# A change to a kernel

A Trainium2 kernel in raw Bass. Each change is traced through the code before it is run; then its result is given, and at the end why.

## The inputs

From the reference program:

~~~python
kernel_name = 'mk_flamingo_gated_d4_seqx_r8_6dfb48'
~~~

The reference program's inputs, by name, type and shape:

~~~text
x: float32 [4, 512, 128]
ctx_1024: float32 [4, 77, 128]
mask_Bx1xSxS2_if1: int32 [4, 1, 512, 77]
mask_BxS2_bk0: bool [4, 77]
g_xattn: float32 [4]
g_ffn: float32 [4]
L0_xattn_qkv_w: float32 [384, 128]
L0_xattn_qkv_b: float32 [384]
L0_xattn_sa_out_w: float32 [128, 128]
L0_xattn_sa_out_b: float32 [128]
L0_xattn_in_proj_w: float32 [384, 128]
L0_xattn_in_proj_b: float32 [384]
L0_xattn_mha_out_w: float32 [128, 128]
L0_xattn_mha_out_b: float32 [128]
L0_xattn_lin1_w: float32 [512, 128]
L0_xattn_lin1_b: float32 [512]
L0_xattn_lin2_w: float32 [128, 512]
L0_xattn_lin2_b: float32 [128]
L0_xattn_ln1_g: float32 [128]
L0_xattn_ln1_b: float32 [128]
L0_xattn_ln2_g: float32 [128]
L0_xattn_ln2_b: float32 [128]
L0_xattn_ln3_g: float32 [128]
L0_xattn_ln3_b: float32 [128]
L0_ffn_gate_w: float32 [16, 128]
L0_ffn_gate_b: float32 [16]
L0_ffn_We1: float32 [16, 128, 64]
L0_ffn_be1: float32 [16, 64]
L0_ffn_We2: float32 [16, 64, 128]
L0_ffn_be2: float32 [16, 128]
L0_ffn_We3: float32 [16, 128, 64]
L0_ffn_be3: float32 [16, 64]
L0_ffn_ws1: float32 [128, 128]
L0_ffn_bs1: float32 [128]
L0_ffn_ws2: float32 [128, 128]
L0_ffn_bs2: float32 [128]
L0_ffn_ws3: float32 [128, 128]
L0_ffn_bs3: float32 [128]
L1_xattn_Wv: float32 [8, 8]
L1_xattn_Wk: float32 [8, 8]
L1_xattn_Wq: float32 [8, 8]
L1_xattn_Wo: float32 [128, 128]
L1_xattn_bo: float32 [128]
L1_ffn_gate_w: float32 [8, 128]
L1_ffn_gate_b: float32 [8]
L1_ffn_W1: float32 [8, 128, 512]
L1_ffn_b1: float32 [8, 512]
L1_ffn_W2: float32 [8, 512, 128]
L1_ffn_b2: float32 [8, 128]
L2_xattn_ln_x_w: float32 [128]
L2_xattn_ln_x_b: float32 [128]
L2_xattn_ln_l_w: float32 [128]
L2_xattn_ln_l_b: float32 [128]
L2_xattn_Wq: float32 [128, 512]
L2_xattn_Wkv: float32 [128, 1024]
L2_xattn_q_scale: float32 [64]
L2_xattn_k_scale: float32 [64]
L2_xattn_Wo: float32 [512, 128]
L2_xattn_ln_o_w: float32 [128]
L2_xattn_ln_o_b: float32 [128]
L2_ffn_gate_w: float32 [8, 128]
L2_ffn_expert_bias: float32 [8]
L2_ffn_w1: float32 [8, 128, 352]
L2_ffn_w2: float32 [8, 352, 128]
L2_ffn_w3: float32 [8, 128, 352]
L3_xattn_Wq1: float32 [128, 128]
L3_xattn_Wk1: float32 [128, 128]
L3_xattn_Wv1: float32 [128, 128]
L3_xattn_Wq2: float32 [128, 128]
L3_xattn_Wk2: float32 [128, 128]
L3_xattn_Wv2: float32 [128, 128]
L3_xattn_fc1_w: float32 [128, 128]
L3_xattn_fc1_b: float32 [128]
L3_xattn_fc2_w: float32 [128, 128]
L3_xattn_fc2_b: float32 [128]
L3_xattn_ln1_g: float32 [128]
L3_xattn_ln1_b: float32 [128]
L3_xattn_ln2_g: float32 [128]
L3_xattn_ln2_b: float32 [128]
L3_xattn_ln3_g: float32 [128]
L3_xattn_ln3_b: float32 [128]
L3_ffn_W_fc: float32 [512, 128]
L3_ffn_b_fc: float32 [512]
L3_ffn_A_fc: float32 [16, 128]
L3_ffn_B_fc: float32 [512, 16]
L3_ffn_W_proj: float32 [128, 512]
L3_ffn_b_proj: float32 [128]
L3_ffn_A_proj: float32 [16, 512]
L3_ffn_B_proj: float32 [128, 16]
~~~

## The kernel

This version passes the check below. Parts that the changes do not touch are left out, as marked.

~~~python
from contextlib import ExitStack
import concourse.bass as bass
from concourse import mybir
F32 = mybir.dt.float32
I32 = mybir.dt.int32
U8 = mybir.dt.uint8
ALU = mybir.AluOpType
ACT = mybir.ActivationFunctionType
AX = mybir.AxisListType
P = 128
B, T, S2 = 4, 512, 77
NT = T // P
J = 2
# ... lines 14 to 33 left out
NORMS = ["l0_in", "l0_1", "l0_2", "l0_3", "l0_moe", "l1_in", "l1_moe", "l2_in", "l2_lat", "l2_out", "l2_moe",
# ... lines 35 to 47 left out
def flamingo_kernel(nc, x, ctx_t, ctx_k, attn_mask, key_mask, gates, blocks, cols, rows, consts, pair_sel, gate16, be2, l1_gate, l2_gate, We1, We2, We3, W1, W2, w1, w2, w3,
                    A_fc, B_fc, A_proj, B_proj, out):
    with ExitStack() as ctx:
# ... lines 51 to 54 left out
        psum = ctx.enter_context(nc.psum_tensor("psum", [P, 8, 512], F32))
        def bank(j, k):
            return psum[:, 4 * j + k, :]
# ... lines 58 to 105 left out
        used = [0]
        def take(n, rows_=P):
            a = arena[0:rows_, used[0]:used[0] + n]
            used[0] += n
            assert used[0] <= 15104, used[0]
            return a
# ... lines 112 to 122 left out
        cleared = sem("cleared")
        setup_done = sem("setup_done")
        setup_pe = sem("setup_pe")
        setup_act = sem("setup_act")
        setup_pool = sem("setup_pool")
        per_pass = []
        def psem(name):
            per_pass.append(sem(name))
            return per_pass[-1]
        norm_in = psem("norm_in")
        norm_var = psem("norm_var")
        norm_rstd = psem("norm_rstd")
        norm_xn = psem("norm_xn")
        norm_out = psem("norm_out")
        norm_T = psem("norm_T")
        norm = Order(*NORMS)
        class Chain:
            def __init__(self, eng, s):
                self.eng, self.s, self.n = eng, s, 0
            def tag(self, ins):
                ins.then_inc(self.s, 1)
                self.n += 1
            def settle(self):
                if self.n:
                    self.eng.wait_ge(self.s, self.n)
            def link(self, ins):
                self.tag(ins)
                self.settle()
        def pe_turn(pe, src, dst):
            for t in range(NT):
                last = nc.tensor.transpose(dst[:, t * P:(t + 1) * P], src[:, t * P:(t + 1) * P], ident)
            return last
        def pe_norm_in(pe, name, j, src):
            pe_turn(pe, src, bank(j, 3)).then_inc(norm_in, 1)
        def pe_norm_out(pe, name, j):
            pe.wait_ge(norm_xn, norm(name, j))
            pe_turn(pe, XN[j][:, :, :].rearrange("p t f -> p (t f)"), bank(j, 2)).then_inc(norm_out, 1)
        def dve_norm(dve, ch, name):
            for j in range(J):
                dve.wait_ge(norm_in, norm(name, j))
                for t in range(NT):
                    ch.tag(nc.vector.bn_stats(stats[j][:, t, :], bank(j, 3)[:, t * P:(t + 1) * P]))
                ch.settle()
                for t in range(NT):
                    ch.tag(nc.vector.bn_aggr(mv[j][:, t, :], stats[j][:, t, :]))
                ch.settle()
                nc.vector.tensor_scalar(var[j][:, :], mv[j][:, :, 1], EPS, None, ALU.add).then_inc(norm_var, 1)
            for j in range(J):
                dve.wait_ge(norm_rstd, norm(name, j))
                for t in range(NT):
                    last = nc.vector.tensor_scalar(XN[j][:, t, :], bank(j, 3)[:, t * P:(t + 1) * P],
                                                   mv[j][:, t, 0:1], rstd[j][:, t:t + 1],
                                                   ALU.subtract, ALU.mult)
                last.then_inc(norm_xn, 1)
        def pool_norm(pool, name):
            for j in range(J):
                pool.wait_ge(norm_var, norm(name, j))
                nc.gpsimd.tensor_tensor(rstd[j][:, :], var[j][:, :], half_sb[:, 0:NT], ALU.pow)\
                    .then_inc(norm_rstd, 1)
        def act_norm(act, name, dst, g=None, b=None):
            for j in range(J):
                act.wait_ge(norm_out, norm(name, j))
                if g is None:
                    ins = nc.scalar.activation(dst[j][:, :], bank(j, 2), ACT.Identity)
                else:
                    ins = nc.scalar.activation(dst[j][:, :], bank(j, 2), ACT.Identity, bias=col(b), scale=col(g))
                ins.then_inc(norm_T, 1)
        def first_max(ch, src, oh, mx, first, n):
            wide = [P, NT, n]
            ch.link(nc.vector.tensor_reduce(mx, src, AX.X, ALU.max))
            ch.link(nc.vector.tensor_tensor(oh, src, mx.unsqueeze(2).to_broadcast(wide), ALU.is_equal))
            ch.link(nc.vector.tensor_tensor(oh, oh, first.unsqueeze(1).to_broadcast(wide), ALU.mult))
            ch.link(nc.vector.tensor_reduce(mx, oh, AX.X, ALU.max))
            ch.link(nc.vector.tensor_tensor(oh, oh, mx.unsqueeze(2).to_broadcast(wide), ALU.is_equal))
        att_scores = psem("att_scores")
        att_centred = psem("att_centred")
        att_exps = psem("att_exps")
        att_inv = psem("att_inv")
        att_normed = psem("att_normed")
        att_turned = psem("att_turned")
# ... lines 203 to 208 stand in the diff
                            for s in range(2)]}
        att_base = {"l0": 0, "l1": len(att_units["l0"])}
        used[0] = 0
        weights = [take(HU * S2) for _ in range(3)]
        weights_t = [take(HU * 2 * P, S2).rearrange("p (h q) -> p h q", q=2 * P) for _ in range(2)]
        k_heads = [take(2 * HU * S2) for _ in range(J)]
        v_heads = [take(16 * (P + 8), S2) for _ in range(J)]
        k_feat = [take(S2) for _ in range(J)]
        row_max = [take(HU) for _ in range(3)]
        row_sum = [take(HU) for _ in range(3)]
        row_inv = [take(HU) for _ in range(3)]
        blocked = [sb(f"blocked{j}", [P, NT * S2])[:, :] for j in range(J)]
        mask_in = [m.bitcast(I32) for m in blocked]
        def head_values(j, hd):
            n = P // hd
            return v_heads[j][:, 0:n * P].rearrange("p (h n) -> p h n", n=P)
        def head_blocks(j, hd):
            n = P // hd
            return v_heads[j][:, 0:n * (P + hd)].rearrange("p (h n) -> p h n", n=P + hd)[:, :, 0:hd]
        def score_banks(u):
            return psum[:, 2 * (u % 2):2 * (u % 2) + 2, 0:4 * S2].rearrange("p b (h s) -> p b h s", s=S2)
        def by_bank(w):
            return w.rearrange("p (b h s) -> p b h s", b=2, s=S2)
        def by_head(w):
            return w.rearrange("p (h s) -> p h s", s=S2)
        def att_pe(pe, layer, Q):
            units, base = att_units[layer], att_base[layer]
            hd, halves = (16, 1) if layer == "l0" else (8, 2)
            def scores(n):
                j, t, half = units[n]
                u = base + n
                if n >= 2:
                    pe.wait_ge(att_centred, u - 1)
                for q in range(2):
                    h = half * HU + 4 * q
                    last = nc.tensor.matmul(psum[:, 2 * (u % 2) + q, 0:4 * S2], Q[j][:, t * P:(t + 1) * P],
                                            k_heads[j][:, h * S2:(h + 4) * S2], start=True, stop=True)
                last.then_inc(att_scores, 1)
            def turn(n):
                u = base + n
                pe.wait_ge(att_normed, u + 1)
                if n >= 1:
                    pe.wait_ge(att_moved, u)
                for h in range(HU):
                    last = nc.tensor.transpose(psum[0:S2, 4 + h // 4, (h % 4) * P:(h % 4 + 1) * P],
                                               weights[u % 3][:, h * S2:(h + 1) * S2], ident)
                last.then_inc(att_turned, 1)
            def outputs_of(g, part):
                j, t, half = units[2 * g]
                pe.wait_ge(att_moved, base + 2 * g + 2)
                for h in range(part * HU // 2, (part + 1) * HU // 2):
                    nh = half * HU + h
                    last = nc.tensor.matmul(psum[:, 6 + j, t * P:(t + 2) * P], head_values(j, hd)[:, nh, :],
                                            weights_t[g % 2][:, h, :], start=(nh == 0), stop=(nh == halves * HU - 1))
                last.then_inc(att_pv, 1)
            scores(0)
            scores(1)
            for n in range(len(units)):
# ... lines 267 to 272 stand in the diff
                outputs_of(len(units) // 2 - 1, part)
        def att_act(act, layer, scale):
            units, base = att_units[layer], att_base[layer]
            def exps(n):
                u = base + n
                act.wait_ge(att_centred, u + 1)
                nc.scalar.activation(weights[u % 3], weights[u % 3], ACT.Exp, scale=scale).then_inc(att_exps, 1)
            exps(0)
            exps(1)
            for n in range(len(units)):
                u, g, s = base + n, n // 2, n % 2
                act.wait_ge(att_turned, u + 1)
                if g >= 2:
                    act.wait_ge(att_pv, base + 2 * g - 2)
                nc.scalar.activation(weights_t[g % 2][:, :, s * P:(s + 1) * P].rearrange("p (b h) q -> p b h q", b=2),
                                     psum[0:S2, 4:6, :].rearrange("p b (h q) -> p b h q", q=P),
                                     ACT.Copy).then_inc(att_moved, 1)
                if n + 2 < len(units):
                    exps(n + 2)
        def att_dve(dve, ch, layer):
            units, base = att_units[layer], att_base[layer]
            def centre(n):
                j, t, half = units[n]
                u = base + n
                w, m = weights[u % 3], row_max[u % 3]
                s = score_banks(u)
                dve.wait_ge(att_scores, u + 1)
                if n >= 3:
                    dve.wait_ge(att_turned, u - 2)
                if layer == "l1":
                    block = blocked[j][:, t * S2:(t + 1) * S2].unsqueeze(1).unsqueeze(1).to_broadcast([P, 2, 4, S2])
                    ch.link(nc.vector.tensor_tensor(by_bank(w), s, block, ALU.add))
                    s = by_bank(w)
                ch.link(nc.vector.tensor_reduce(m.rearrange("p (b h) -> p b h", b=2), s, AX.X, ALU.max))
                nc.vector.tensor_tensor(by_bank(w), s, m.rearrange("p (b h) -> p b h", b=2).unsqueeze(3)
                                        .to_broadcast([P, 2, 4, S2]), ALU.subtract).then_inc(att_centred, 1)
            centre(0)
            centre(1)
            for n in range(len(units)):
                u = base + n
                dve.wait_ge(att_exps, u + 1)
                ch.link(nc.vector.tensor_reduce(row_sum[u % 3], by_head(weights[u % 3]), AX.X, ALU.add))
                if n >= 3:
                    dve.wait_ge(att_normed, u - 2)
                nc.vector.reciprocal(row_inv[u % 3], row_sum[u % 3]).then_inc(att_inv, 1)
                if n + 2 < len(units):
                    centre(n + 2)
        def att_pool(pool, layer):
            for u in range(att_base[layer], att_base[layer] + len(att_units[layer])):
                pool.wait_ge(att_inv, u + 1)
                w = by_head(weights[u % 3])
                nc.gpsimd.tensor_tensor(w, w, row_inv[u % 3].unsqueeze(2).to_broadcast([P, HU, S2]), ALU.mult)\
                    .then_inc(att_normed, 1)
        def att_halves(layer):
            return att_base[layer] + len(att_units[layer])
        x_new = psem("x_new")
        x_blk = Order("l0_attn", "l0_moe", "l1_attn", "l1_moe", "l2_attn", "l2_moe", "l3_attn", "l3_ffn")
        l0_prod = psem("l0_prod")
        l0_p = Order("kv", "v", "sa", "q", "mo", "up", "down")
        l0_act = psem("l0_act")
        l0_a = Order("k", "v", "q", "ca", "up", "y")
        l0_dve = psem("l0_dve")
        l0_d = Order("r1", "kv", "r2", "r3")
        used[0] = 0
        hidden = [take(4 * T) for _ in range(J)]
        def l0_attn_pe(pe):
            for j in range(J):
                pe_norm_in(pe, "l0_in", j, XT[j][:, :])
            for j in range(J):
                nc.tensor.matmul(bank(j, 0)[:, 0:S2], blk("l0_k"), ctxT[j][:, :], start=True, stop=True)
                nc.tensor.matmul(bank(j, 1)[0:S2, 0:P], ctxT[j][:, :], blk("l0_mv"), start=True, stop=True)\
                    .then_inc(l0_prod, 1)
            for j in range(J):
                pe_norm_out(pe, "l0_in", j)
            for j in range(J):
                pe.wait_ge(norm_T, norm("l0_in", j))
                nc.tensor.matmul(bank(j, 3), blk("l0_v"), FA[j][:, :], start=True, stop=True).then_inc(l0_prod, 1)
            for j in range(J):
                pe.wait_ge(l0_act, l0_a("v", j))
                nc.tensor.matmul(bank(j, 2), blk("l0_sa"), FB[j][:, :], start=True, stop=True).then_inc(l0_prod, 1)
            for j in range(J):
                pe.wait_ge(l0_dve, l0_d("r1", j))
                pe_norm_in(pe, "l0_1", j, FC[j][:, :])
            for j in range(J):
                pe_norm_out(pe, "l0_1", j)
            for j in range(J):
                pe.wait_ge(norm_T, norm("l0_1", j))
                nc.tensor.matmul(bank(j, 3), blk("l0_q"), FA[j][:, :], start=True, stop=True).then_inc(l0_prod, 1)
            pe.wait_ge(l0_act, l0_a("q", J - 1))
            pe.wait_ge(l0_dve, l0_d("kv", J - 1))
            att_pe(pe, "l0", FB)
            for j in range(J):
                pe.wait_ge(l0_act, l0_a("ca", j))
                nc.tensor.matmul(bank(j, 2), blk("l0_mo"), FC[j][:, :], start=True, stop=True).then_inc(l0_prod, 1)
            for j in range(J):
                pe.wait_ge(l0_dve, l0_d("r2", j))
                pe_norm_in(pe, "l0_2", j, FB[j][:, :])
            for j in range(J):
                pe_norm_out(pe, "l0_2", j)
            for j in range(J):
                pe.wait_ge(norm_T, norm("l0_2", j))
                for c in range(4):
                    last = nc.tensor.matmul(bank(j, c), blk(f"l0_up{c}"), FA[j][:, :], start=True, stop=True)
                last.then_inc(l0_prod, 1)
            for j in range(J):
                pe.wait_ge(l0_act, l0_a("up", j))
                for c in range(4):
                    last = nc.tensor.matmul(bank(j, 0), blk(f"l0_down{c}"), hidden[j][:, c * T:(c + 1) * T],
                                            start=(c == 0), stop=(c == 3))
                last.then_inc(l0_prod, 1)
            for j in range(J):
                pe.wait_ge(l0_dve, l0_d("r3", j))
                pe_norm_in(pe, "l0_3", j, FB[j][:, :])
            for j in range(J):
                pe_norm_out(pe, "l0_3", j)
        def l0_attn_act(act):
            for j in range(J):
                act.wait_ge(l0_prod, l0_p("kv", j))
                nc.scalar.activation(k_feat[j], bank(j, 0)[:, 0:S2], ACT.Identity, bias=col("l0_bk"))\
                    .then_inc(l0_act, 1)
            act_norm(act, "l0_in", FA)
            for j in range(J):
                act.wait_ge(l0_prod, l0_p("v", j))
                nc.scalar.activation(FB[j][:, :], bank(j, 3), ACT.Identity, bias=col("l0_bv")).then_inc(l0_act, 1)
            act_norm(act, "l0_1", FA, "ln1_g", "ln1_b")
            for j in range(J):
                act.wait_ge(l0_prod, l0_p("q", j))
                nc.scalar.activation(FB[j][:, :], bank(j, 3), ACT.Identity, bias=col("l0_bq")).then_inc(l0_act, 1)
            att_act(act, "l0", 0.25)
            for j in range(J):
                act.wait_ge(att_pv, att_halves("l0"))
                nc.scalar.activation(FC[j][:, :], psum[:, 6 + j, :], ACT.Identity, bias=col("l0_bmv")).then_inc(l0_act, 1)
            act_norm(act, "l0_2", FA, "ln2_g", "ln2_b")
            for j in range(J):
                act.wait_ge(l0_prod, l0_p("up", j))
                for c in range(4):
                    last = nc.scalar.activation(hidden[j][:, c * T:(c + 1) * T], bank(j, c), ACT.Relu,
                                                bias=col(f"l0_bup{c}"))
                last.then_inc(l0_act, 1)
            act_norm(act, "l0_3", FA, "ln3_g", "ln3_b")
        def l0_attn_dve(dve, ch):
            dve_norm(dve, ch, "l0_in")
            for j in range(J):
                dve.wait_ge(l0_prod, l0_p("sa", j))
                nc.vector.scalar_tensor_tensor(FC[j][:, :], bank(j, 2), col("l0_bo"), FA[j][:, :],
# ... lines 418 to 429 stand in the diff
                dve.wait_ge(l0_prod, l0_p("mo", j))
                nc.vector.scalar_tensor_tensor(FB[j][:, :], bank(j, 2), col("l0_bmo"), FA[j][:, :],
                                               ALU.add, ALU.add).then_inc(l0_dve, 1)
            dve_norm(dve, ch, "l0_2")
            for j in range(J):
                dve.wait_ge(l0_prod, l0_p("down", j))
                nc.vector.scalar_tensor_tensor(FB[j][:, :], bank(j, 0), col("l0_bdown"), FA[j][:, :],
                                               ALU.add, ALU.add).then_inc(l0_dve, 1)
            dve_norm(dve, ch, "l0_3")
            for j in range(J):
                dve.wait_ge(norm_T, norm("l0_3", j))
                nc.vector.scalar_tensor_tensor(XT[j][:, :], FA[j][:, :], tg_sb[:, 0:1], XT[j][:, :],
                                               ALU.mult, ALU.add).then_inc(x_new, 1)
        def l0_attn_pool(pool):
            pool_norm(pool, "l0_in")
            for j in range(J):
                last = nc.gpsimd.memset(v_heads[j], 0.0)
            last.then_inc(att_zeros, 1)
            pool_norm(pool, "l0_1")
            att_pool(pool, "l0")
            pool_norm(pool, "l0_2")
            pool_norm(pool, "l0_3")
        route_e = psem("route_e")
        route_x = psem("route_x")
        route = Order("l0", "l1", "l2")
        logit = [sb(f"logit{j}", [P, NT, 16]) for j in range(J)]
        score = [sb(f"score{j}", [P, NT, 16]) for j in range(J)]
        chosen = [sb(f"chosen{j}", [P, 2, NT, 16]) for j in range(J)]
        combine = [sb(f"combine{j}", [P, NT, 16]) for j in range(J)]
        route_max = [sb(f"route_max{j}", [P, NT]) for j in range(J)]
        def route_exp(act, name):
            for j in range(J):
                act.wait_ge(route_e, route(name, j))
                n = 16 if name == "l0" else 8
                nc.scalar.activation(logit[j][:, :, 0:n], logit[j][:, :, 0:n], ACT.Exp).then_inc(route_x, 1)
        def route_centre(ch, name, j, logits, n, bias=None):
            l, wide = logit[j][:, :, 0:n], [P, NT, n]
            if bias is not None:
                ch.link(nc.vector.tensor_tensor(l, logits, bias.unsqueeze(1).to_broadcast(wide), ALU.add))
                logits = l
            ch.link(nc.vector.tensor_reduce(route_max[j][:, :], logits, AX.X, ALU.max))
            nc.vector.tensor_tensor(l, logits, route_max[j][:, :].unsqueeze(2).to_broadcast(wide), ALU.subtract)\
                .then_inc(route_e, 1)
        def route_softmax(dve, ch, name, j, n):
            l, wide = logit[j][:, :, 0:n], [P, NT, n]
            dve.wait_ge(route_x, route(name, j))
            ch.link(nc.vector.tensor_reduce(route_max[j][:, :], l, AX.X, ALU.add))
            ch.link(nc.vector.reciprocal(route_max[j][:, :], route_max[j][:, :]))
            ch.link(nc.vector.tensor_tensor(l, l, route_max[j][:, :].unsqueeze(2).to_broadcast(wide), ALU.mult))
        def choose_two(ch, j, src, n, first):
            a, b = chosen[j][:, 0, :, 0:n], chosen[j][:, 1, :, 0:n]
            first_max(ch, src, a, route_max[j][:, :], first, n)
            ch.link(nc.vector.scalar_tensor_tensor(src, a, 2 * LOW, src, ALU.mult, ALU.add))
            first_max(ch, src, b, route_max[j][:, :], first, n)
        def pe_logits(pe, dst, xT, gate, n):
            for t in range(NT):
                last = nc.tensor.matmul(dst[:, t * n:(t + 1) * n], xT[:, t * P:(t + 1) * P], gate,
                                        start=True, stop=True)
            return last
        def pe_turn_combine(pe, dst, j, n):
            for t in range(NT):
                last = nc.tensor.transpose(dst[0:n, t * P:(t + 1) * P], combine[j][:, t, 0:n], ident)
            return last
        used[0] = 0
        combine_t = [take(T, 16) for _ in range(J)]
        m0_gate = [take(T) for _ in range(J)]
        m0_mid = [take(T) for _ in range(J)]
        m0_hid = [take(T) for _ in range(J)]
        m0_lin = [take(T) for _ in range(J)]
        L0_EARLY = 8
        m0_early = [take(T) for _ in range(L0_EARLY)]
        pair_sums = [take(16 * 6) for _ in range(J)]
        group_sc = [take(16) for _ in range(J)]
        group_a = [take(16) for _ in range(J)]
        group_b = [take(16) for _ in range(J)]
        PAIRS = 8
        l0m_prod = psem("l0m_prod")
        l0m_p = Order("gate", "turn", "y")
        l0m_route = psem("l0m_route")
        l0m_ct = psem("l0m_ct")
# ... lines 510 to 519 left out
        def l0_moe_pe(pe):
            for j in range(J):
                pe.wait_ge(x_new, x_blk("l0_attn", j))
                pe_norm_in(pe, "l0_moe", j, XT[j][:, :])
            for j in range(J):
                pe_norm_out(pe, "l0_moe", j)
            pe.wait_ge(loaded_l0_moe, 16 * len(L0_MOE_LOADS))
            for j in range(J):
                pe.wait_ge(norm_T, norm("l0_moe", j))
# ... lines 529 to 553 left out
                if u >= L0_EARLY:
                    last = products(p, j)
                last.then_inc(l0m_front, 1)
            def back(u):
                p, j = l0m_units[u]
                pe.wait_ge(l0m_hid, u + 1)
                nc.tensor.matmul(bank(j, 3), we2_sb[:, p, :], m0_hid[j], start=False, stop=(p == PAIRS - 1))\
                    .then_inc(l0m_back, 1)
            for u in range(len(l0m_units)):
                front(u)
                if u < J:
                    nc.tensor.matmul(bank(u, 3), be2_sb[:, :], combine_t[u], start=False, stop=False)
                if u >= 1:
                    back(u - 1)
            back(len(l0m_units) - 1)
        def l0_moe_act(act):
            act_norm(act, "l0_moe", FA)
            route_exp(act, "l0")
            for v, (p, j) in enumerate(l0m_ahead):
                act.wait_ge(l0m_early, v + 1)
                if v >= J:
                    act.wait_ge(l0m_mid, v - J + 1)
                nc.scalar.activation(m0_gate[j], bank(j, 0), ACT.Silu, bias=col(f"be1_{p}" if p < PAIRS else "bs1"))
                nc.scalar.activation(m0_lin[j], bank(j, 1), ACT.Identity,
                                     bias=col(f"be3_{p}" if p < PAIRS else "bs3")).then_inc(l0m_pair, 1)
            for j in range(J):
                act.wait_ge(l0m_prod, l0m_p("turn", j))
                nc.scalar.activation(combine_t[j], bank(j, 2)[0:16, :], ACT.Copy).then_inc(l0m_ct, 1)
            for u, (p, j) in enumerate(l0m_units):
                if u >= L0_EARLY:
                    act.wait_ge(l0m_front, u + 1)
                    act.wait_ge(l0m_hid, u - J + 1)
                    nc.scalar.activation(m0_gate[j], bank(j, 0), ACT.Silu, bias=col(f"be1_{p}")).then_inc(l0m_silu, 1)
            for j in range(J):
                act.wait_ge(l0m_back, len(l0m_units) + j + 1)
                nc.scalar.activation(FB[j][:, :], bank(j, 3), ACT.Identity, bias=col("bs2")).then_inc(l0m_y, 1)
        def l0_moe_dve(dve, ch):
            dve_norm(dve, ch, "l0_moe")
            for j in range(J):
                dve.wait_ge(l0m_prod, l0m_p("gate", j))
                route_centre(ch, "l0", j, bank(j, 2)[:, 0:64].rearrange("p (t e) -> p t e", e=16), 16)
            for j in range(J):
                route_softmax(dve, ch, "l0", j, 16)
                sc, s16 = score[j], score[j][:, :, :].rearrange("p t (g i) -> p (t g) i", i=4)
                ch.link(nc.vector.tensor_tensor(sc[:, :, :], logit[j][:, :, :],
                                                rows_sb[:, 0:16].unsqueeze(1).to_broadcast([P, NT, 16]), ALU.add))
                ps = pair_sums[j].rearrange("p (g k) -> p g k", k=6)
                ch.tag(nc.vector.tensor_tensor(ps[:, :, 0:3], s16[:, :, 0:3], s16[:, :, 1:4], ALU.add))
                ch.tag(nc.vector.tensor_tensor(ps[:, :, 3:5], s16[:, :, 0:2], s16[:, :, 2:4], ALU.add))
                ch.link(nc.vector.tensor_tensor(ps[:, :, 5:6], s16[:, :, 0:1], s16[:, :, 3:4], ALU.add))
                ch.link(nc.vector.tensor_reduce(group_sc[j], ps, AX.X, ALU.max))
                g = group_sc[j].rearrange("p (t g) -> p t g", g=4)
                ga = group_a[j].rearrange("p (t g) -> p t g", g=4)
                gb = group_b[j].rearrange("p (t g) -> p t g", g=4)
                first_max(ch, g, ga, route_max[j][:, :], const("first4"), 4)
                ch.link(nc.vector.scalar_tensor_tensor(g, ga, LOW, g, ALU.mult, ALU.add))
                first_max(ch, g, gb, route_max[j][:, :], const("first4"), 4)
                ch.link(nc.vector.tensor_tensor(group_a[j], group_a[j], group_b[j], ALU.add))
                ch.link(nc.vector.tensor_scalar(group_a[j], group_a[j], 1.0, -LOW, ALU.subtract, ALU.mult))
                ch.link(nc.vector.tensor_tensor(s16, s16, group_a[j].unsqueeze(2).to_broadcast([P, 16, 4]), ALU.add))
                choose_two(ch, j, sc[:, :, :], 16, const("first16"))
                ch.link(nc.vector.tensor_tensor(combine[j][:, :, :], chosen[j][:, 0, :, :], chosen[j][:, 1, :, :],
                                                ALU.add))
                nc.vector.tensor_tensor(combine[j][:, :, :], combine[j][:, :, :], logit[j][:, :, :], ALU.mult)\
                    .then_inc(l0m_route, 1)
            for u, (p, j) in enumerate(l0m_units):
                if u < L0_EARLY:
                    dve.wait_ge(l0m_mid, u + 1)
                    mid = m0_early[u]
                else:
                    mid = m0_mid[j]
                    dve.wait_ge(l0m_silu, u - L0_EARLY + 1)
                    ch.link(nc.vector.scalar_tensor_tensor(mid, bank(j, 1), col(f"be3_{p}"), m0_gate[j],
                                                           ALU.add, ALU.mult))
                dve.wait_ge(l0m_front, u + 1)
                dve.wait_ge(l0m_back, u + 1)
                nc.vector.tensor_tensor(m0_hid[j], bank(j, 2), mid, ALU.mult).then_inc(l0m_hid, 1)
            for j in range(J):
                dve.wait_ge(l0m_y, j + 1)
                nc.vector.scalar_tensor_tensor(XT[j][:, :], FB[j][:, :], tg_sb[:, 4:5], XT[j][:, :],
                                               ALU.mult, ALU.add).then_inc(x_new, 1)
        def l0_moe_pool(pool):
            pool_norm(pool, "l0_moe")
            for v, (p, j) in enumerate(l0m_ahead):
                pool.wait_ge(l0m_pair, v + 1)
                dst = m0_early[v] if p < PAIRS else m0_hid[j]
                nc.gpsimd.tensor_tensor(dst, m0_gate[j], m0_lin[j], ALU.mult).then_inc(l0m_mid, 1)
        l1_prod = psem("l1_prod")
        l1_p = Order("kv", "q", "o")
        l1_act = psem("l1_act")
        l1_a = Order("k", "q", "ca", "y")
        l1_dve = psem("l1_dve")
        def l1_attn_pe(pe):
            for j in range(J):
                pe.wait_ge(x_new, x_blk("l0_moe", j))
                pe_norm_in(pe, "l1_in", j, XT[j][:, :])
            pe.wait_ge(loaded_later, 16 * len(LATER_LOADS))
            for j in range(J):
                nc.tensor.matmul(bank(j, 0)[:, 0:S2], blk("l1_k"), ctxT[j][:, :], start=True, stop=True)
                nc.tensor.matmul(bank(j, 1)[0:S2, 0:P], ctxT[j][:, :], blk("l1_v"), start=True, stop=True)\
                    .then_inc(l1_prod, 1)
            for j in range(J):
                pe_norm_out(pe, "l1_in", j)
            for j in range(J):
                pe.wait_ge(norm_T, norm("l1_in", j))
                nc.tensor.matmul(bank(j, 3), blk("l1_q"), FA[j][:, :], start=True, stop=True).then_inc(l1_prod, 1)
            pe.wait_ge(l1_act, l1_a("q", J - 1))
            pe.wait_ge(l1_dve, J)
            att_pe(pe, "l1", FB)
            for j in range(J):
                pe.wait_ge(l1_act, l1_a("ca", j))
                nc.tensor.matmul(bank(j, 2), blk("l1_o"), FC[j][:, :], start=True, stop=True).then_inc(l1_prod, 1)
        def l1_attn_act(act):
            for j in range(J):
                act.wait_ge(l1_prod, l1_p("kv", j))
                nc.scalar.activation(k_feat[j], bank(j, 0)[:, 0:S2], ACT.Copy).then_inc(l1_act, 1)
            act_norm(act, "l1_in", FA)
            for j in range(J):
                act.wait_ge(l1_prod, l1_p("q", j))
                nc.scalar.activation(FB[j][:, :], bank(j, 3), ACT.Copy).then_inc(l1_act, 1)
            att_act(act, "l1", 1.0 / float(P) ** 0.5)
            for j in range(J):
                act.wait_ge(att_pv, att_halves("l1"))
                nc.scalar.activation(FC[j][:, :], psum[:, 6 + j, :], ACT.Copy).then_inc(l1_act, 1)
            for j in range(J):
# ... lines 679 to 694 stand in the diff
                nc.vector.scalar_tensor_tensor(XT[j][:, :], FA[j][:, :], tg_sb[:, 1:2], XT[j][:, :],
# ... lines 696 to 705 stand in the diff
        l1m_p = Order("gate", "count", "turn")
        l1m_route = psem("l1m_route")
        l1m_r = Order("chosen", "combine")
        l1m_ct = psem("l1m_ct")
        l1m_front = psem("l1m_front")
        l1m_act = psem("l1m_act")
        l1m_back = psem("l1m_back")
        l1m_early = psem("l1m_early")
        l1m_spread = psem("l1m_spread")
        l1m_sum = psem("l1m_sum")
        e8_units = [(e, j) for e in range(E8) for j in range(J)]
        EARLY = 4
        used[0] = 2 * T
        m1_hid = [take(4 * T) for _ in range(2)]
        m1_w = [take(T) for _ in range(2)]
        m1_part = [take(T) for _ in range(2)]
        m1_out = [take(T) for _ in range(EARLY)]
        before = [sb(f"before{j}", [P, 2, NT + 1, E8]) for j in range(J)]
        def route_bank(j):
            return psum[:, 4 + j, :]
        def l1_moe_pe(pe):
            for j in range(J):
                pe.wait_ge(x_new, x_blk("l1_attn", j))
                pe_norm_in(pe, "l1_moe", j, XT[j][:, :])
            for j in range(J):
                pe_norm_out(pe, "l1_moe", j)
            for j in range(J):
                pe.wait_ge(norm_T, norm("l1_moe", j))
                pe_logits(pe, route_bank(j), FA[j], l1_gate_sb[:, :], E8).then_inc(l1m_prod, 1)
            def counts(j):
                pe.wait_ge(l1m_route, l1m_r("chosen", j))
                nc.tensor.matmul(route_bank(j)[:, 0:64], const("upto"), chosen[j][:, :, :, 0:E8],
                                 start=True, stop=True)
                nc.tensor.matmul(route_bank(j)[:, 64:128], const("ones"), chosen[j][:, :, :, 0:E8],
                                 start=True, stop=True).then_inc(l1m_prod, 1)
            def turn(j):
                pe.wait_ge(l1m_route, l1m_r("combine", j))
                pe_turn_combine(pe, route_bank(j), j, E8).then_inc(l1m_prod, 1)
            def spread(u):
                e, j = e8_units[u]
                return nc.tensor.matmul(psum[:, 4 + u % 2, :], expert_pick(e), combine_t[j][0:E8, :],
                                        start=True, stop=True)
            def front(u):
                e, j = e8_units[u]
                if u >= 1:
                    pe.wait_ge(l1m_act, u)
                for c in range(4):
                    last = nc.tensor.matmul(psum[:, c, :], l1w1_sb[:, e, c * P:(c + 1) * P], FA[j][:, :],
                                            start=True, stop=True)
                if u >= EARLY:
                    if u < EARLY + 2:
                        pe.wait_ge(l1m_sum, u - 1)
                    last = spread(u)
                last.then_inc(l1m_front, 1)
            def back(u):
                e, j = e8_units[u]
                pe.wait_ge(l1m_act, u + 1)
                if u >= EARLY + 2:
                    pe.wait_ge(l1m_sum, u - 1)
                elif u >= 2:
                    pe.wait_ge(l1m_early, u - 1)
                for c in range(4):
                    last = nc.tensor.matmul(psum[:, 6 + u % 2, :], l1w2_sb[:, e, c, :],
                                            m1_hid[u % 2][:, c * T:(c + 1) * T], start=(c == 0), stop=(c == 3))
                last.then_inc(l1m_back, 1)
            for u in range(len(e8_units)):
                front(u)
                if u >= 1:
                    back(u - 1)
                if u == 1:
                    for j in range(J):
                        counts(j)
                elif u == 2:
                    for j in range(J):
                        turn(j)
                    pe.wait_ge(l1m_ct, J)
                    for v in range(2):
                        spread(v).then_inc(l1m_spread, 1)
                elif u == 3:
                    for v in range(2, 4):
# ... lines 786 to 811 left out
        def l1_moe_dve(dve, ch):
            dve_norm(dve, ch, "l1_moe")
# ... lines 814 to 861 left out
            for j in range(J):
                dve.wait_ge(l1m_sum, len(e8_units))
                nc.vector.scalar_tensor_tensor(XT[j][:, :], FB[j][:, :], tg_sb[:, 5:6], XT[j][:, :],
                                               ALU.mult, ALU.add).then_inc(x_new, 1)
        def l1_moe_pool(pool):
            pool_norm(pool, "l1_moe")
        L2H, KC = 8, 5
        HD = 64
        used[0] = 0
# ... lines 871 to 926 left out
        def l2_attn_pe(pe):
            for j in range(J):
                pe.wait_ge(x_new, x_blk("l1_moe", j))
# ... lines 930 to 1075 left out
        def l2_attn_dve(dve, ch):
# ... lines 1077 to 1087 left out
            dve_norm(dve, ch, "l2_in")
            dve_norm(dve, ch, "l2_lat")
# ... lines 1090 to 1131 left out
            dve_norm(dve, ch, "l2_out")
            for j in range(J):
                dve.wait_ge(norm_T, norm("l2_out", j))
                nc.vector.scalar_tensor_tensor(XT[j][:, :], FB[j][:, :], tg_sb[:, 2:3], XT[j][:, :],
                                               ALU.mult, ALU.add).then_inc(x_new, 1)
        def l2_attn_pool(pool):
# ... lines 1138 to 1141 left out
            pool_norm(pool, "l2_in")
            pool.wait_ge(x_new, x_blk("l1_moe", J - 1))
            ones = v_wide.rearrange("p k (h two) n -> p (k h) (two n)", two=2)[:, :, HD:HD + P]
            nc.gpsimd.memset(ones, 1.0).then_inc(l2_ones, 1)
            pool_norm(pool, "l2_lat")
            pool_norm(pool, "l2_out")
# ... lines 1148 to 1158 left out
        used[0] = 2 * T
# ... lines 1160 to 1164 left out
        def l2_moe_pe(pe):
            for j in range(J):
                pe.wait_ge(x_new, x_blk("l2_attn", j))
# ... lines 1168 to 1225 left out
        def l2_moe_dve(dve, ch):
            dve_norm(dve, ch, "l2_moe")
# ... lines 1228 to 1257 left out
            for j in range(J):
                dve.wait_ge(l2m_back, units * HC)
                nc.vector.scalar_tensor_tensor(XT[j][:, :], psum[:, 6 + j, :], tg_sb[:, 6:7], XT[j][:, :],
                                               ALU.mult, ALU.add).then_inc(x_new, 1)
        def l2_moe_pool(pool):
            pool_norm(pool, "l2_moe")
# ... lines 1264 to 1278 left out
        used[0] = 0
# ... lines 1280 to 1291 left out
        def l3_attn_pe(pe):
            for j in range(J):
                pe.wait_ge(x_new, x_blk("l2_moe", j))
# ... lines 1295 to 1421 left out
        def l3_attn_dve(dve, ch):
# ... lines 1423 to 1426 left out
            dve_norm(dve, ch, "l3_in")
# ... lines 1428 to 1457 left out
            dve_norm(dve, ch, "l3_1")
# ... lines 1459 to 1479 left out
            dve_norm(dve, ch, "l3_2")
# ... lines 1481 to 1484 left out
            dve_norm(dve, ch, "l3_3")
            for j in range(J):
                dve.wait_ge(norm_T, norm("l3_3", j))
                nc.vector.scalar_tensor_tensor(XT[j][:, :], FA[j][:, :], tg_sb[:, 3:4], XT[j][:, :],
                                               ALU.mult, ALU.add).then_inc(x_new, 1)
        def l3_attn_pool(pool):
            for name in ("l3_in", "l3_1", "l3_2", "l3_3"):
                pool_norm(pool, name)
# ... lines 1493 to 1496 left out
        used[0] = 0
        hidden3 = [take(4 * T) for _ in range(J)]
        def l3_ffn_pe(pe):
            for j in range(J):
                pe.wait_ge(x_new, x_blk("l3_attn", j))
# ... lines 1502 to 1526 left out
        def l3_ffn_dve(dve, ch):
            dve_norm(dve, ch, "l3_ffn")
            for j in range(J):
                dve.wait_ge(l3f_act, l3f_a("y", j))
                nc.vector.scalar_tensor_tensor(FC[j][:, :], FB[j][:, :], tg_sb[:, 7:8], XT[j][:, :],
                                               ALU.mult, ALU.add).then_inc(x_new, 1)
        def l3_ffn_pool(pool):
            pool_norm(pool, "l3_ffn")
# ... lines 1535 to 1606 left out
        def _(sp):
# ... lines 1608 to 1619 left out
            def store(b, j):
                sp.wait_ge(x_new, x_blk("l3_ffn", j))
# ... lines 1622 to 1625 left out
            with sp.Fori(0, PASSES - 1) as i:
                sp.wait_ge(x_new, x_blk("l3_attn", J - 1))
# ... lines 1628 to 1774 left out
~~~

## The check

Each version is built for the chip and then run in the instruction-level simulator with its race detector on. The run must end, and the outputs must be finite and agree with the reference within bounds. A version can fail by a data race, a semaphore race, a deadlock, NaN or inf, wrong values, a read of memory that it has not written, or a refusal by the build. The simulator fills memory that was never written with NaN and refuses most reads of bytes that still belong to an earlier tile.

## Change 1, to the kernel above

~~~diff
--- before.py
+++ after.py
@@ -203,6 +203,7 @@
         att_moved = psem("att_moved")
         att_pv = psem("att_pv")
         att_zeros = psem("att_zeros")
+        att_values = psem("att_values")
         HU = 8
         att_units = {"l0": [(j, t, 0) for j in range(J) for t in range(NT)],
                      "l1": [(j, 2 * tp + s, h) for j in range(J) for tp in range(NT // 2) for h in range(2)
@@ -267,6 +268,8 @@
                 if n + 2 < len(units):
                     scores(n + 2)
                 turn(n)
+                if n == 2:
+                    pe.wait_ge(att_values, J if layer == "l0" else 2 * J)
                 if n >= 2:
                     outputs_of(n // 2 - 1, n % 2)
             for part in range(2):
@@ -418,12 +421,13 @@
                                                ALU.add, ALU.add).then_inc(l0_dve, 1)
             for j in range(J):
                 dve.wait_ge(l0_act, l0_a("k", j))
-                dve.wait_ge(att_zeros, 1)
-                ch.tag(nc.vector.tensor_copy(head_blocks(j, 16), bank(j, 1)[0:S2, 0:P].rearrange("p (h d) -> p h d", d=16)))
                 nc.vector.tensor_tensor(k_heads[j][:, 0:HU * S2].rearrange("p (h s) -> p h s", s=S2),
                                         k_feat[j].unsqueeze(1).to_broadcast([P, HU, S2]),
                                         const("heads16").unsqueeze(2).to_broadcast([P, HU, S2]), ALU.mult)\
                     .then_inc(l0_dve, 1)
+                dve.wait_ge(att_zeros, 1)
+                nc.vector.tensor_copy(head_blocks(j, 16), bank(j, 1)[0:S2, 0:P].rearrange("p (h d) -> p h d", d=16))\
+                    .then_inc(att_values, 1)
             dve_norm(dve, ch, "l0_1")
             att_dve(dve, ch, "l0")
             for j in range(J):
@@ -679,16 +683,18 @@
                 act.wait_ge(l1_prod, l1_p("o", j))
                 nc.scalar.activation(FA[j][:, :], bank(j, 2), ACT.Identity, bias=col("l1_bo")).then_inc(l1_act, 1)
         def l1_attn_dve(dve, ch):
+            dve_norm(dve, ch, "l1_in")
             for j in range(J):
                 dve.wait_ge(l1_act, l1_a("k", j))
-                dve.wait_ge(att_zeros, 2)
-                ch.tag(nc.vector.tensor_copy(head_blocks(j, 8), bank(j, 1)[0:S2, 0:P].rearrange("p (h d) -> p h d", d=8)))
                 ch.tag(nc.vector.tensor_scalar(blocked[j], mask_in[j], 0.0, -1e20, ALU.is_equal, ALU.mult))
                 nc.vector.tensor_tensor(k_heads[j].rearrange("p (h s) -> p h s", s=S2),
                                         k_feat[j].unsqueeze(1).to_broadcast([P, 16, S2]),
                                         const("heads8").unsqueeze(2).to_broadcast([P, 16, S2]), ALU.mult)\
                     .then_inc(l1_dve, 1)
-            dve_norm(dve, ch, "l1_in")
+            for j in range(J):
+                dve.wait_ge(att_zeros, 2)
+                nc.vector.tensor_copy(head_blocks(j, 8), bank(j, 1)[0:S2, 0:P].rearrange("p (h d) -> p h d", d=8))\
+                    .then_inc(att_values, 1)
             att_dve(dve, ch, "l1")
             for j in range(J):
                 dve.wait_ge(l1_act, l1_a("y", j))
@@ -696,10 +702,10 @@
                                                ALU.mult, ALU.add).then_inc(x_new, 1)
         def l1_attn_pool(pool):
             pool.wait_ge(x_new, x_blk("l0_moe", J - 1))
+            pool_norm(pool, "l1_in")
             for j in range(J):
                 last = nc.gpsimd.memset(v_heads[j], 0.0)
             last.then_inc(att_zeros, 1)
-            pool_norm(pool, "l1_in")
             att_pool(pool, "l1")
         E8 = 8
         l1m_prod = psem("l1m_prod")
~~~

### Trace

1. The diff, hunk by hunk.
 - New per-pass semaphore `att_values`.
 - `att_pe`: at n == 2 a wait on `att_values`, J=2 in l0 and 2*J=4 in l1, before the first `outputs_of`.
 - `l0_attn_dve`: the value copy (PSUM `bank(j, 1)` to `v_heads[j]`) moves behind the `k_heads` product. It increments `att_values` and no longer tags `ch`. The `att_zeros` wait moves with it.
 - `l1_attn_dve`: `dve_norm(..., "l1_in")` moves to the front. The value copies go into a second j loop after both `k_heads` products.
 - `l1_attn_pool`: `pool_norm` now precedes the memset of `v_heads`.

2. `att_values` counts. In l0 two copies give 2, the wait is 2. In l1 two more give 4, the wait is 4. The l1 copies come after all of l0 on the DVE, so no other increment can meet the l0 wait. `psem` appends it to `per_pass`; the clearing lines are left out.

3. Reads of `v_heads`. `outputs_of` is first called at n=2 with g=0, part=0, directly after the new wait, and every later call follows it on the PE. So the written values are ordered with their readers, and the memset is ordered with the copy by `att_zeros` (1, then 2).

4. l0: who reuses the copied banks? `bank(j, 1)` is PSUM bank 1 for j=0 and bank 5 for j=1. `scores(0)` has u=0 and writes banks 0 and 1. Does PE wait for the copies? It waits `l0_a("q", J - 1)`; that activation needs the q matmul, which needs `norm_T` of l0_1, which needs `norm_xn` of l0_1. The DVE emits that after `dve_norm(dve, ch, "l0_1")`, later than both copies. The Trainium skill (VectorE page) states that a next op which is not held may start early, but its PSUM/engine pages give VectorE a strict FIFO queue; beyond that, `dve_norm` has several settled links behind the copies. Bank 5 is written by `turn(0)`, which also waits `att_normed` and hence `att_inv`, later again. The l0 place closes.

5. l1: can the reordered norm deadlock? PE issues both `pe_norm_in` and the kv matmuls before waiting `norm_xn`. DVE needs `norm_in`, then `norm_rstd`; Pool runs `pool_norm` before its memset and needs only `x_new` and `norm_var`. DVE then needs `l1_a("k", j)`, which ACT issues before `act_norm`. The att_zeros wait for 2 needs only Pool's memset after its norm. No cycle.

6. l1: `blocked[j]` is tagged but no longer settled by `dve_norm`. Its first reader is `centre(0)`, behind `dve.wait_ge(att_scores, u + 1)`. Those scores follow `pe.wait_ge(l1_dve, J)`, incremented by the `k_heads` products issued after the mask ops on the FIFO engine. The path gives the reader a semaphore wait behind later DVE work, so no fault is drawn from it.

7. l1: the same question as in step 4, for bank 1. The kv matmul writes `bank(0, 1)` = bank 1, partitions 0:77, columns 0:128. DVE order is now: norm l1_in, mask and `k_heads` for j=0 (`l1_dve`=1), mask and `k_heads` for j=1 (`l1_dve`=2), wait `att_zeros` 2, copy j=0 from bank 1, copy j=1 from bank 5. PE waits `l1_a("q", J - 1)` and `pe.wait_ge(l1_dve, J)`, then runs `scores(0)`: base=8, u=8, u%2=0, so q=1 writes `psum[:, 1, 0:308]`. `scores` waits on `att_centred` only for n >= 2.

8. Does the q activation imply the copies, as in l0? It depends on `norm_xn` of l1_in, which now comes before `k_heads` and the copies. `l1_dve`=2 is met before copy j=0 is issued. The `att_values` wait stands at n == 2, after `scores(0)` to `scores(3)` and `turn(0)`. Nothing orders the matmul into bank 1 after the DVE read of bank 1. The DVE may additionally be held by Pool's memset of two 2176-column tiles, which widens the window. Overlapping quadrants 0 to 2 and columns 0:128 are shared, so the bytes conflict as well as the bank. The Trainium skill (PSUM page) says that a TensorE write and a VectorE access on one bank and quadrant are not arbitrated by the chip.

9. Bank 5 in l1: `turn(0)` waits `att_normed` 9, which follows `att_inv` from `att_dve`, after the copies. Closed; only bank 1 is open.

10. Weighing: l0 holds, counts hold, no cycle. In l1 the release `l1_dve` no longer covers the j=0 value copy, while `scores(0)` overwrites its source. Late copying would also put scores into `v_heads`, giving wrong values, but the unordered access is met first. The forecast is a data race on PSUM bank 1 between PE and DVE.

Verdict before the run: it fails with a data race (chance of passing: 4 in 100).

### Result

The version failed with a data race.

~~~text
PsumBankConflict: PSUM bank conflict (core 0): PE WRITE(psum) and the earlier DVE READ(psum) both use PSUM bank 1, partitions 0-31, and nothing orders them: the earlier instruction is DVE instruction #323 and engine PE is only synchronized with DVE instructions through #322.
Prior Instruction I-4083 : DVE TensorCopy wait:S[att_zeros]>=2 out=[dt.float32@arena_set+8408:[[15104, 77], [136, 16], [1, 8]]] in=[dt.float32@psum_set+512:[[4096, 77], [1, 128]]]  update:S[att_values]++1
Current Instruction I-830 :  PE Matmult out=[dt.float32@psum_set+512:[[4096, 128], [1, 308]]] in=[dt.float32@arena_set+6252:[[15104, 128], [1, 308]], dt.float32@FB0_set:[[512, 128], [1, 128]]] start_tensor_calc=True stop_tensor_calc=True tile_size=(128, 128) tile_position=(0, 0)  update:S[att_scores]++1
~~~

## Trying a fix

Steps 7 and 8 found it: DVE #323 is the j=0 value copy, and I-830 is `scores(0)` with q=1. `l1_dve` at 2 reaches only #322. PE needs `att_values` at J + 1 = 3 before `att_pe`; waiting there keeps the copies late.

~~~diff
--- before.py
+++ after.py
@@ -664,4 +664,5 @@
             pe.wait_ge(l1_act, l1_a("q", J - 1))
             pe.wait_ge(l1_dve, J)
+            pe.wait_ge(att_values, J + 1)
             att_pe(pe, "l1", FB)
             for j in range(J):
~~~

The third `att_values` increment belongs to the l1 copy of j=0, so bank 1 is read before `scores(0)` writes it. The fourth follows on the DVE, so the count is ordered. No cycle arises: the copy needs `l1_act` and Pool's memset, neither of which needs `att_pe`. Bank 5 stays covered by `att_normed`, and later readers by the wait at n == 2. A hidden fault over left-out arena or mask lines remains the main risk. Chance of passing: 91 in 100.

The patched version passed the check.

The pass confirms that the wait for the third `att_values` increment closes the race and exposes no second fault in this check; the patched version was not run on a chip. It cures the fault and keeps the late copies. PE's first l1 scores now wait for the copy of j=0, hence for Pool's memset. The q = 0 matmul into bank 0 is held too; the j=1 copy may still overlap.

## Why change 1 failed

Rule: a PE write and a VectorE access of the same bank and quadrant must be ordered one after the other, and here the write must come after the read; the Trainium skill's PSUM page says that the chip neither arbitrates nor stalls. Before change 1, each l1 value copy stood ahead of its `k_heads` product, whose `l1_dve` increment covered it. Here the matmul also overwrites the copied columns, so a chip is exposed too (not run).

The trace in hindsight. Steps 7 and 8 decided it, and the pass with one added wait bears them out. The result also fits step 4, since the pair named is the l1 one (`[136, 16], [1, 8]`).

Step 8 is imprecise on one point: it places the `att_values` wait "after `scores(0)` to `scores(3)` and `turn(0)`". By the loop, n = 2 first issues `scores(4)` and `turn(2)`, so the wait also follows `scores(4)`, `turn(1)` and `turn(2)`. The finding stands. Step 4 says that `norm_xn` of l0_1 is emitted after the call of `dve_norm`; the call itself emits it, still later than both copies. The counts of step 2, and the 3 of the fix, hold in every pass only if `att_values` is cleared between passes, and those lines are left out.

To carry over. When a PSUM read is moved behind the instruction whose increment lets TensorE proceed, list every later matmul or transpose into that bank and its quadrants, not only the readers of the copied result, and check that some wait ahead of the first one still covers the read.
